# A change to a kernel

A Trainium2 kernel in Tile. Each change is traced through the code before it is run; then its result is given, and at the end why.

## The inputs

From the reference program:

~~~python
kernel_name = 'mk_adaln_attn_ffn_d1_seqx_r4_3b4c06'
~~~

The reference program's inputs, by name, type and shape:

~~~text
x: float32 [32, 64, 1024]
itok_B_0_2: int32 [32]
itok_B_0_7: int32 [32]
L0_cond_W: float32 [1024, 1024]
L0_cond_lora_A: float32 [5, 1024, 32]
L0_cond_lora_B_w: float32 [1024, 32]
L0_attn_w_qkv: float32 [1536, 1024]
L0_attn_b_qkv: float32 [1536]
L0_attn_w_o: float32 [1024, 1024]
L0_attn_b_o: float32 [1024]
L0_cond2_W: float32 [1024, 1024]
L0_cond2_Wr: float32 [8, 1024]
L0_cond2_A: float32 [8, 16, 1024]
L0_cond2_B: float32 [8, 1024, 16]
L0_ffn_W_base: float32 [1024, 1024]
L0_ffn_b_base: float32 [1024]
L0_ffn_W_router: float32 [8, 1024]
L0_ffn_A: float32 [8, 16, 1024]
L0_ffn_B: float32 [8, 1024, 16]
~~~

## The kernel

This version passes the check below. Parts that the changes do not touch are left out, as marked.

~~~python
import math
from contextlib import ExitStack
from functools import partial
import numpy as np
import concourse.bacc as bacc
import concourse.bass as bass
import concourse.tile as tile
from concourse import mybir
from concourse._compat import with_exitstack
from concourse.bass_utils import run_bass_kernel_spmd
F32 = mybir.dt.float32
I32 = mybir.dt.int32
# ... lines 13 to 15 left out
P = 128
D = 1024
KC = D // P
B, S = 32, 64
T = B * S
HD, NH, NKV = 32, 32, 8
E, R = 8, 16
NL, LR = 5, 32
TH = T // 2
BH = TH // S
NT = TH // P
NS = TH // 512
BS = 512 // S
WG = 256
NQ = D + 2 * NKV * HD
NF = D + E * R + E
# ... lines 32 to 64 left out
def block_kernel(ctx: ExitStack, tc: tile.TileContext, a, out: bass.AP):
    nc = tc.nc
    PSUM = bass.MemoryType.PSUM
    const = ctx.enter_context(tc.tile_pool(name="const", bufs=1))
    xp = ctx.enter_context(tc.tile_pool(name="xp", bufs=1))
    wp = ctx.enter_context(tc.tile_pool(name="wp", bufs=2))
    scratch = ctx.enter_context(tc.tile_pool(name="scratch", bufs=1, space=bass.MemoryType.DRAM))
# ... lines 72 to 78 left out
    def tmp(name):
        return tp.tile([P, 512], F32, tag="t", name=name)
    def small(name):
        return sm.tile([P, NT, E], F32, tag="small", name=name, bufs=12)
    late = {}
# ... lines 84 to 97 left out
    in_order.enter_context(
        tc.manual_schedule(
            engines={mybir.EngineType.SP, mybir.EngineType.PE, mybir.EngineType.DVE}
# ... lines 101 to 110 left out
    rows_of = const.tile([P, B], I32, tag="rows_of", name="rows_of")
# ... lines 112 to 129 left out
    H = KC // 2
# ... lines 131 to 167 left out
    def columns(name, pool, b, n, h=H):
        tiles = [pool.tile([P, h, 512], F32, tag=f"sum{j}", name=f"sum{j}_{name}") for j in range(4)]
# ... lines 170 to 178 left out
    class Group:
# ... lines 180 to 190 left out
        def right(self, x, kc):
# ... lines 192 to 196 left out
        def sum(self, x):
            return tmp(f"{self.name}_{x}")[:, : self.n]
        def mult(self, ps, left, right, first=False):
# ... lines 200 to 208 left out
        def more(self, ps, r, c):
# ... lines 210 to 215 left out
        def p1(self):
# ... lines 217 to 220 left out
        def p6(self):
            self.y, self.add01 = self.bank("y"), self.sum("u1")
            self.mult(self.y, "s2", "t2", True)
            nc.vector.tensor_add(self.add01, self.y, self.add10)
            self.tell(0, 1, self.add01)
        def p5(self):
            self.z = self.bank("z")
            self.mult(self.z, "s1", "t1", True)
            if not self.late:
                self.more(self.z, 1, 1)
        def p7(self):
            self.mult(self.y, "s3", "t3")
            self.add11 = self.sum("u2")
            nc.vector.tensor_add(self.add11, self.y, self.add10)
            self.tell(1, 1, self.add11)
        def out11(self):
            self.out(1, 1, self.z, self.add11)
        def p2(self):
            self.mult(self.x, "12", "21")
            if not self.late:
                self.out00()
        def out00(self):
            self.more(self.x, 0, 0)
            self.out(0, 0, self.x, None)
        def p3(self):
            self.mult(self.z, "s4", "22")
            self.more(self.z, 0, 1)
            self.out(0, 1, self.z, self.add01)
        def p4(self):
            self.mult(self.y, "22", "t4")
            if not self.late:
                self.out10()
        def out10(self):
            self.more(self.y, 1, 0)
            self.out(1, 0, self.y, self.add10)
        MAIN = ("p1", "p6", "p5", "p7", "out11", "p2", "p3", "p4")
        EARLY = ("p1", "p2", "p6", "p5", "p7", "out11", "p4", "p3")
        def main(self):
            for step in self.MAIN:
                getattr(self, step)()
        def early(self):
            for step in self.EARLY:
                getattr(self, step)()
    class Quarter(Group):
        def sum(self, x):
            if x != "u1":
                self.pair = tmp(f"{self.name}_{x}")
            at = self.n if x == "u1" else 0
            return self.pair[:, at : at + self.n]
        def begin(self):
            self.p1()
            self.p6()
        def middle(self):
            for step in (self.p5, self.p2, self.p7, self.out11):
                step()
        def end(self):
            self.p4()
            self.p3()
    SEVEN = (
        *(("p1", "11", "11"), ("p6", "s2", "t2"), ("p2", "12", "21"), ("p7", "s3", "t3")),
        *(("p5", "s1", "t1"), ("p3", "s4", "22"), ("p4", "22", "t4")),
    )
    PRIOR = {"p6": "a", "p2": "a", "p7": "b", "p3": "b", "p4": "c"}
    KEPT = {"p1": "a", "p6": "b", "p7": "c", "p5": "z"}
    OUT = {"p2": (0, 0), "p3": (0, 1), "p4": (1, 0), "p5": (1, 1)}
    class RankGroup(Group):
        def __init__(self, name, w, s, t, out, rank, z_bank=group_bank):
            super().__init__(name, w, s, t, out, late=True)
            self.rank, self.z_bank = rank, z_bank
        def rows(self, ps, r, c, at):
            lhs, rhs = self.rank(r, c, slice(at * LR, (at + 1) * LR))
            nc.tensor.matmul(ps, lhs, rhs, start=False, stop=True, skip_group_check=True)
        def p5(self):
            self.z = self.z_bank(f"{self.name}_z")[:, : self.n]
            self.mult(self.z, "s1", "t1", True)
        def last_rows(self):
            self.rows(self.z, 0, 1, 3)
        def out01(self):
            self.out(0, 1, self.z, self.add01)
        def together(self, held=None):
            for at, (ps, r, c) in enumerate(((self.x, 0, 0), (self.y, 1, 0), (self.z, 1, 1))):
                self.rows(ps, r, c, at)
            if held is not None:
                held.last_rows()
            self.out11()
            self.out(0, 0, self.x, None)
            if held is not None:
                held.out01()
        def p4(self):
            self.mult(self.y, "22", "t4")
            self.out(1, 0, self.y, self.add10)
        def p3(self):
            self.mult(self.z, "s4", "22")
        def main(self, begun=0, held=None):
            steps = (
                *(self.p1, self.p6, self.p5, self.p7, self.p2),
                *(lambda: self.together(held), self.p4, self.p3),
            )
            for step in steps[begun:]:
                step()
    def load_w(from_, name):
        w = wp.tile([P, KC, WG], F32, tag="w", name=f"w_{name}")
# ... lines 323 to 340 stand in the diff
        n = BS // len(tiles)
        ps = ps_tile(f"h_{hf}_{s}")
        rows = tmp(f"rows_{hf}_{s}")
        def half(i):
            for b in range(BS):
                for g in range(4):
                    kc = i * 4 + g
                    nc.tensor.matmul(
                        ps[g * LR : (g + 1) * LR, b * S : (b + 1) * S],
                        tiles[b // n][:, b % n, kc * LR : (kc + 1) * LR],
                        x[kc][:, (s * BS + b) * S : (s * BS + b + 1) * S],
# ... lines 352 to 355 left out
            if i == 1:
                nc.scalar.mul(rows, ps, 0.5)
        def stacked():
            ps = ps_tile(f"low_{hf}_{s}")
            nc.tensor.matmul(ps, stack, rows, start=True, stop=True)
            nc.scalar.copy(low[:, s * 512 : (s + 1) * 512], ps)
        return lambda: half(0), lambda: half(1), stacked
    def new_low(hf):
        return hp.tile([P, TH], F32, tag="hw", name=f"low_{hf}")
    later = []
    def done_later():
        while later:
            later.pop(0)()
    cqkv = scratch.tile([P, KC, NQ], F32, tag="cqkv", name="cqkv")
    cffn = scratch.tile([P, KC, NF], F32, tag="cffn", name="cffn")
    cf7 = scratch.tile([P, 7, 8, 2, 2, P], F32, tag="cf7", name="cf7")
    FACTORS = ("s1", "s2", "11", "21", "12", "22", "s3", "s4")
    b1q = const.tile([P, NQ], F32, tag="b1q", name="b1q")
    b1d = const.tile([P, 5, P], F32, tag="b1d", name="b1d")
    b2s = scratch.tile([P, NF], F32, tag="b2s", name="b2s")
    wos = scratch.tile([P, 8, 4, 2, P], F32, tag="wos", name="wos")
    def differences(dst, src, n):
# ... lines 378 to 384 stand in the diff
                for kc in range(KC):
                    nc.tensor.matmul(
# ... lines 387 to 393 stand in the diff
            banks = {at: ps_tile(f"{name}_{at}") for at in range(0, n, 512)}
            def stacked(at, rows):
                ps = ps_tile(f"{name}s_{at}")
                nc.tensor.matmul(ps, stack, rows, start=True, stop=True)
                nc.scalar.copy(dst[:, at : at + 512], ps)
            def half(i):
                for at, ps in banks.items():
                    for g in range(4):
                        kc = i * H + g
                        nc.tensor.matmul(
                            ps[g * LR : (g + 1) * LR], low[:, kc, :], right[:, kc, at : at + 512],
                            start=i == 0, stop=i == 1,
                        )
                    if i == 1:
                        rows = tmp(f"{name}o_{at}")
                        nc.scalar.copy(rows, ps)
                        later.append(lambda at=at, rows=rows: stacked(at, rows))
            return lambda: half(0), lambda: half(1)
        def halves(right, n):
            return lambda kc, c: right[:, kc, c * n // 2 : (c + 1) * n // 2]
        def sums_of(name, right, n):
            t = Columns(halves(right, n), n // 2, H, [None] * 4)
            def make(*which):
                for j in which:
                    s = gen.tile([P, H, 512], F32, tag=f"sum{j}", name=f"sum{j}_{name}")
                    t.tiles[j] = [s[:, kc, :] for kc in range(H)]
                    for kc in range(H):
                        t.make(kc, (j,))
            return t, make
        def multiply(
            name, inner, t, n, dst, at, diagonal=False, first=(), order=None, after={}, kept=None
        ):
            h = n // 2
            ws, groups = list(first), {}
            which = (0, 1, 2, 3) if kept is None else (0, 2, 1, 3)
            def load(g):
                while len(ws) <= min(g, 3):
                    ws.append(load_w(a[inner][which[len(ws)]], f"{name}{len(ws)}"))
            def out(g, r, c, ps, add):
                o = tmp(f"{name}{g}{r}{c}")[:, :h] if kept is None else kept(g, r, c)
                if add is None:
                    nc.scalar.copy(o, ps)
                else:
                    nc.vector.tensor_add(o, ps, add)
# ... lines 438 to 440 left out
                if kept is None:
                    nc.scalar.dma_start(dst[:, g + r * H, at + c * h : at + (c + 1) * h], o)
            done = list(order) if order is not None else [(0, step) for step in Group.EARLY]
            done += [(g, step) for g in range(done[-1][0] + 1, 4) for step in Group.MAIN]
            for g, step in done:
                if g not in groups:
                    load(g + 1)
                    s = weight_sums(ws[g], f"{name}{g}")
                    groups[g] = Group(f"{name}{g}", ws[g], s, t, partial(out, g))
                getattr(groups[g], step)()
                if (g, step) in after:
                    after[g, step](ws[g])
        wq = gen.tile([P, KC, D], F32, tag="right", name="wq")
        wkv = gen.tile([P, KC, NQ - D], F32, tag="wkv", name="wkv")
        w3 = gen.tile([P, KC, D], F32, tag="right", name="w3")
        w3x = gen.tile([P, KC, NF - D], F32, tag="w3x", name="w3x")
        b1 = gen.tile([P, KC, LR], F32, tag="b1", name="b1")
        w0, w1 = (wp.tile([P, KC, WG], F32, tag="w", name=f"w_cq{g}") for g in range(2))
        first_half, second_half = slice(0, H), slice(H, KC)
        outs = [slice(r * P, (r + 1) * P) for r in range(2)]
        nc.sync.dma_start(w0[:, first_half, outs[0]], a["w1"][0, :, first_half, outs[0]])
        for c in range(2):
            cols = slice(c * D // 2, (c + 1) * D // 2)
            for kc in range(H):
# ... lines 465 to 468 left out
        nc.sync.dma_start(w0[:, first_half, outs[1]], a["w1"][0, :, first_half, outs[1]])
        nc.sync.dma_start(w0[:, second_half], a["w1"][0, :, second_half])
        for kc in range(H, KC):
# ... lines 472 to 474 left out
        nc.sync.dma_start(cst, a["consts"])
        b1q_rows = rank_rows("b1q", b1, wq, D, b1q)
        t_cq = columns("cq", gen, halves(wq, D), 512)
        for j in range(3):
            for kc in range(H):
                t_cq.make(kc, (j,))
        t_ckv, make_ckv = sums_of("ckv", wkv, NQ - D)
        t_cf, make_cf = sums_of("cf", w3, D)
        first_pass = {}
# ... lines 484 to 490 stand in the diff
            first_pass["x"], first_pass["low"] = load_x(0), new_low(0)
        def first_ranks(s):
            *halves_of_ranks, stacked = ranks(0, s, first_pass["x"], first_pass[s], first_pass["low"])
            for step in halves_of_ranks:
                step()
            later.append(stacked)
            if s == 0:
                gather_first(1)
        def after_first_sum(w):
            done_later()
            for kc in range(H):
# ... lines 502 to 507 left out
        multiply(
            "cq", "w1", t_cq, D, cqkv, 0, first=(w0, w1),
            order=[
                *((0, "p1"), (1, "p1"), (0, "p2"), (1, "p2"), (0, "p6"), (0, "p5"), (0, "p7"), (1, "p6")),
                *((0, "out11"), (0, "p4"), (1, "p5"), (1, "p7"), (0, "p3"), (1, "out11"), (1, "p4"), (1, "p3")),
            ],
            after={
                (0, "p1"): lambda w: b1q_rows[0](),
                (0, "p2"): load_first,
                (0, "p6"): after_first_sum,
                (1, "p3"): load_kv,
                (2, "p7"): lambda w: first_ranks(0),
                (2, "p4"): lambda w: done_later(),
                (3, "p7"): lambda w: first_ranks(1),
                (3, "out11"): lambda w: make_ckv(0, 1, 2),
                (3, "p4"): lambda w: done_later(),
# ... lines 524 to 528 left out
        def load_w3(w):
            nc.sync.dma_start(w3, a["w3"][:, :, :D])
            nc.sync.dma_start(w3x, a["w3"][:, :, D:])
        multiply(
            "ckv", "w1", t_ckv, NQ - D, cqkv, D,
            after={
                (0, "p1"): lambda w: b1kv_rows[1](),
                (0, "p7"): lambda w: done_later(),
                (1, "p4"): load_w3,
                (3, "out11"): lambda w: make_cf(0, 1),
# ... lines 539 to 542 left out
        b2 = hp.tile([P, TH], F32, tag="hw", name="b2").rearrange("p (k o) -> p k o", o=P)
        nc.sync.dma_start(b2, a["b2"])
        def narrow(g, w):
            for r in range(2):
                ps = ps_tile(f"cx{g}{r}")
                for kc in range(KC):
                    nc.tensor.matmul(
                        ps[:, : NF - D], w[:, kc, r * P : (r + 1) * P], w3x[:, kc, :],
                        start=kc == 0, stop=kc == KC - 1,
                    )
                o = tmp(f"cx{g}{r}")[:, : NF - D]
                nc.scalar.copy(o, ps[:, : NF - D])
                nc.scalar.dma_start(cffn[:, (0, 2, 1, 3)[g] + r * H, D:], o)
        def wo_sums(*ns):
            for n in ns:
                wo = gen.tile([P, H, WG], F32, tag="w_os", name=f"w_os{n}")
                nc.sync.dma_start(wo, a["wo"][n % 4, :, n // 4 * H : (n // 4 + 1) * H, :])
                s = gen.tile([P, 4, 2, P], F32, tag="s_os", name=f"s_os{n}")
                weight_sums(wo, None, s)
                nc.gpsimd.dma_start(wos[:, n], s)
        cf = gen.tile([P, 2, 2, 2, 512], F32, tag="wkv", name="cf")
        at_of = {left: n for n, (_, left, _) in enumerate(SEVEN)}
        def block_of(left):
            r, k = int(left[0]) - 1, int(left[1]) - 1
# ... lines 567 to 580 stand in the diff
            a11, a21, a12, a22 = (pairs(v)[:, i] for v in x for i in range(2))
            s, t = (tmp(f"cft{kappa}{left}{i}") for i in range(2))
            s1, s2, s3, s4 = (pairs(v)[:, i] for v in (s, t) for i in range(2))
            nc.vector.tensor_add(s1, a21, a22)
            nc.vector.tensor_sub(s2, s1, a11)
            nc.vector.tensor_sub(s3, a11, a21)
            nc.vector.tensor_sub(s4, a12, s2)
            for at, two in enumerate((s, *x, t)):
                nc.sync.dma_start(
# ... lines 590 to 624 stand in the diff
                (0, "p1"): lambda w: (low_rows("b2x", b2, w3x, NF - D, b2s[:, D:]), wo_sums(0)),
                (0, "p7"): lambda w: wo_sums(1),
# ... lines 627 to 648 stand in the diff
    def load_late():
        nc.sync.dma_start(late["logits"][:, :, E : 2 * E], cffn[:, :, NF - E :])
    def gates_of(n, hf, lgv, more):
        nm = f"r{n}_{hf}"
        def wide(v):
            return v.unsqueeze(2).to_broadcast([P, NT, E])
        def one(name):
            return sm.tile([P, NT], F32, tag="one", name=f"{name}{nm}", bufs=10)
        em = em8.unsqueeze(1).to_broadcast([P, NT, E])
        l1 = small(f"l1{nm}")
        nc.vector.tensor_add(l1, lgv, more)
        def first_max(lv, k):
            m = one(f"m{k}")
            nc.vector.tensor_reduce(m, lv, AX.X, ALU.max)
            eq = small(f"eq{k}{nm}")
            nc.vector.tensor_tensor(eq, lv, wide(m), ALU.is_equal)
            nc.vector.tensor_mul(eq, eq, em)
            i = one(f"i{k}")
            nc.vector.tensor_reduce(i, eq, AX.X, ALU.min)
            oh = small(f"oh{k}{nm}")
            nc.vector.tensor_tensor(oh, em, wide(i), ALU.is_equal)
# ... lines 670 to 672 left out
        nc.vector.scalar_tensor_tensor(l2, oh1, -3e38, l1, ALU.mult, ALU.add)
        m2, oh2 = first_max(l2, 2)
        e = one("e")
        nc.vector.tensor_sub(e, m2, m1)
        nc.scalar.activation(e, e, AF.Exp)
        g1 = one("g1")
        nc.vector.tensor_scalar(g1, e, 0.5, 0.5, ALU.mult, ALU.add)
        nc.vector.reciprocal(g1, g1)
        g2 = one("g2")
        nc.vector.tensor_mul(g2, g1, e)
        nc.vector.tensor_mul(oh1, oh1, wide(g1))
        nc.vector.tensor_mul(oh2, oh2, wide(g2))
        nc.vector.tensor_add(oh1, oh1, oh2)
        gates = late["pool"].tile([P, NT, E, R], F32, tag="gates", name=f"gates{nm}")
        nc.gpsimd.tensor_copy(gates, oh1.unsqueeze(3).to_broadcast([P, NT, E, R]))
        return gates
    def gates_turned(n, hf, gates):
        nm, turned = f"r{n}_{hf}", []
        for s in range(NS):
            gp = ps_tile(f"gp{nm}_{s}")
            for i in range(4):
                nc.tensor.transpose(
                    gp[:, i * P : (i + 1) * P],
                    gates[:, s * 4 + i, :, :].rearrange("p e r -> p (e r)"),
                    ident,
                )
            gs = tmp(f"gs{nm}_{s}")
            nc.scalar.copy(gs, gp)
            turned.append(gs)
        return turned
    def scaled(n, hf, h, gs):
        nm = f"r{n}_{hf}"
        both = hp.tile([P, TH], F32, tag="hw", name=f"hw{nm}")
        hw = [both[:, s * 512 : (s + 1) * 512] for s in range(NS)]
        for s in range(NS):
            nc.vector.tensor_mul(hw[s], h[s], gs[s])
# ... lines 709 to 734 stand in the diff
            return low.rearrange("p (b c t) -> p b c t", c=2, t=S)[:, :, c, :]
        k = act.tile([P, 2, BH, S], F32, tag="k", name=f"k_{hf}")
        v = act.tile([P, NT, NKV * HD], F32, tag="v", name=f"v_{hf}")
        def rope(oc, s, raw):
            bs = slice(s, BH, 2)
            dst = q[:, oc // 4, bs, oc % 4, :] if oc < KC else k[:, oc - KC, bs, :]
            c3 = cos.unsqueeze(1).to_broadcast([P, BS, S])
            s3 = sin.unsqueeze(1).to_broadcast([P, BS, S])
            t2 = tmp(f"t2_{hf}_{oc}_{s}")
            rv, t2v = by_sequence(raw), by_sequence(t2)
            nc.vector.stream_shuffle(t2, raw, [i ^ 1 for i in range(32)])
            nc.gpsimd.tensor_mul(rv, rv, c3)
            nc.vector.tensor_mul(t2v, t2v, s3)
            rotated()
            unfinished.append((dst, rv, t2v))
        unfinished = []
        def rotated():
# ... lines 752 to 758 stand in the diff
                oc = 2 * g + r
                raw = tmp(f"raw_{hf}_{oc}_{c}")
                bias = bqk[:, oc : oc + 1]
                if add is None:
                    nc.scalar.activation(raw, ps, AF.Identity, bias=bias)
                else:
                    nc.vector.scalar_tensor_tensor(raw, ps, bias, add, ALU.add, ALU.add)
                rope(oc, c, raw)
            def rank(r, c, rows):
                b = b1d[rows, g, :] if (r, c) == (0, 1) else b1q[rows, (2 * g + r) * P : (2 * g + r + 1) * P]
                return b, low_half(c)[rows]
            return RankGroup(f"qk{hf}{g}", w, weight_sums(w, f"qk{hf}{g}"), xt, out, rank, z_bank)
        begun = {}
        def v_ranks(*ts):
            for at, t in enumerate(ts):
                begun[t] = group_bank(f"v_{hf}_{t}")[:, :WG]
                rows = slice(at * LR, (at + 1) * LR)
                nc.tensor.matmul(
                    begun[t],
                    low[rows, t * P : (t + 1) * P],
                    b1q[rows, 5 * WG :],
# ... lines 780 to 783 left out
        def v_mult(t):
            for kc in range(KC):
                nc.tensor.matmul(
# ... lines 787 to 790 left out
                    stop=kc == KC - 1,
                    skip_group_check=True,
                )
        def v_out(t):
            nc.vector.tensor_add(v[:, t, :], begun.pop(t), bv)
        def scores(u):
            g, b0 = u // 4, u % 4 * 4
            sc = [ps_tile(f"sc_{hf}_{u}_{j}") for j in range(4)]
            for n in range(8):
                mp, b = n // 4, b0 + n % 4
                for j in range(4):
                    rows = slice(j * HD, (j + 1) * HD)
                    nc.tensor.matmul(
                        sc[j][:, n * S : (n + 1) * S],
                        q[rows, g, b, 2 * mp : 2 * mp + 2, :].rearrange("p m t -> p (m t)"),
                        k[rows, g, b, :],
# ... lines 807 to 811 left out
        def per_key(v):
            return v.rearrange("p (n t) -> p n t", t=S)
        def wide(v):
            return v.unsqueeze(2).to_broadcast([P, 8, S])
        def masked(u, sc=None, js=range(4)):
            sc = sc or scores(u)
            for j in js:
                e = ep.tile([P, 512], F32, tag="e", name=f"e_{hf}_{u}_{j}")
                nc.vector.tensor_add(
                    per_key(e), per_key(sc[j]), mask.unsqueeze(1).to_broadcast([P, 8, S])
                )
                units.setdefault(u, []).append(e)
        def maxima(u, js=range(4)):
            for j in js:
                ev = per_key(units[u][j])
                top = sm.tile([P, 8], F32, tag="top", name=f"top_{hf}_{u}_{j}", bufs=6)
                nc.vector.tensor_reduce(top, ev, AX.X, ALU.max)
                nc.gpsimd.tensor_sub(ev, ev, wide(top))
        def normalised(u):
            for e in units[u]:
                nc.scalar.activation(e, e, AF.Exp, scale=SCALE)
            for two in range(2):
                tot = sm.tile([P, 2, 8], F32, tag="tot", name=f"tot_{hf}_{u}_{two}", bufs=4)
                es = [per_key(e) for e in units[u][2 * two : 2 * two + 2]]
                for i in range(2):
                    nc.vector.tensor_reduce(tot[:, i], es[i], AX.X, ALU.add)
                nc.vector.reciprocal(tot, tot)
                for i in range(2):
                    nc.gpsimd.tensor_mul(es[i], es[i], wide(tot[:, i]))
        def turned(u):
            turned = []
            for j, e in enumerate(units.pop(u)):
                pt = ps_tile(f"pt_{hf}_{u}_{j}")
                for n in range(4):
                    nc.tensor.transpose(pt[:, n * P : (n + 1) * P], e[:, n * P : (n + 1) * P], ident)
                ws = wsp.tile([P, 512], F32, tag="ws", name=f"ws_{hf}_{u}_{j}")
                nc.scalar.copy(ws, pt)
                turned.append(ws)
            return turned
        def values(u, turned, bank=ps_tile):
            g, b0 = u // 4, u % 4 * 4
            av = [bank(f"av_{hf}_{u}_{b}") for b in range(2)]
            for i in range(2):
                for j in range(4):
                    for b in range(2):
                        rows, head = slice(b * S, (b + 1) * S), 4 * g + j
                        nc.tensor.matmul(
                            av[b][j * HD : (j + 1) * HD, i * 256 : (i + 1) * 256],
                            v[rows, b0 // 2 + i, head * HD : (head + 1) * HD],
                            turned[j][rows].rearrange("p (m i q) -> p i m q", m=2, i=2)[:, i],
# ... lines 862 to 869 left out
        pair = qk_pair(4)
# ... lines 871 to 880 left out
        for g in (0, 1):
            held, pair = pair, qk_pair(g, (ps_tile, group_bank)[g])
# ... lines 883 to 897 left out
        def o_sums(G, tiles, u0, u1):
            b0, b1 = 2 * (u0 % 4), 2 * (u1 - 1) % 8 + 2
# ... lines 900 to 907 left out
        def o_pairs(G, p, ws, t, banks):
# ... lines 909 to 911 left out
            def group(i):
# ... lines 913 to 917 left out
                def out_o(r, c, ps, add):
                    xo = x_half(g + r * H, c)
                    bias = bo[:, g + r * H : g + r * H + 1]
                    to, more = (xo, xo) if last or add is None else (by_sequence(add), by_sequence(add))
# ... lines 922 to 928 left out
            return [group(i) for i in range(2)]
        with tc.manual_schedule():
            rotated()
            pair, held = qk_pair(2), None
            for u in range(2):
                g = pair
                g.p1()
                g.p6()
# ... lines 937 to 943 left out
                g.p7()
                g.p2()
                normalised(u)
                g.together(held)
                if u == 0:
                    held, pair = g, qk_pair(3, ps_tile)
                else:
                    wv = load_w(cqkv[:, :, 5 * WG :], f"v{hf}")
                g.p4()
                g.p3()
# ... lines 954 to 958 left out
            pools.close()
            wsp = scoped(f"ws{hf}", 4)
            sums = scoped(f"sums_o{hf}")
            t0 = [sums.tile([P, 2, 512], F32, tag=f"sum{j}", name=f"sum{j}_o{hf}0") for j in range(4)]
# ... lines 963 to 989 left out
            for u in range(4, 8):
                o = pairs[u - 4]
                ws = turned(u)
                o.p1()
# ... lines 994 to 1000 left out
                o.p6()
# ... lines 1002 to 1006 left out
                o.p7()
                if u < 6:
                    masked(u + 2, sc, range(2, 4))
                o.out11()
                o.p2()
# ... lines 1012 to 1016 left out
                o.p4()
                if u < 6:
                    maxima(u + 2, range(2, 4))
                o.p3()
            o_sums(1, t1, 7, 8)
            ot = Columns(o_columns(1), 512, 2, t1)
            wo1 = o_load(1, 1)
            pairs = o_pairs(1, 0, wo0, ot, (group_bank, ps_tile))
            pools.close()
            yp = scoped(f"sums_y{hf}", side="right")
            xt = columns(f"y{hf}", yp, x_half, 512)
            for p in range(2):
                for step in ("p1", "p6", "p5", "p7", "p2", "out11", "p4", "p3"):
                    for o in pairs:
                        getattr(o, step)()
                    if p == 1 and step in ("p5", "out11"):
# ... lines 1033 to 1038 stand in the diff
        b3 = fp.tile([P, D], F32, tag="b3", name=f"b3_{hf}")
        nc.sync.dma_start(b3, a["b3"])
        bd = fp.tile([P, 2, 10, P], F32, tag="bd", name=f"bd_{hf}")
        for kc in range(2, H):
            xt.make(kc)
        def right_of(right):
            if right[0] == "t":
                t = xt.whole[1 if right == "t4" else int(right[1]) - 1]
                return lambda kc, c: t[:, kc, c * 256 : (c + 1) * 256]
            k, c0 = int(right[0]) - 1, int(right[1]) - 1
            return lambda kc, c: x_half(k * H + kc, c0)[:, c * 4 : c * 4 + 4]
        def inner_columns(n):
            right = SEVEN[n][2]
            s = wp.tile([P, 2, 4, 2, P], F32, tag="s", name=f"s_f{hf}{n}")
            s = s.rearrange("p a b c o -> p (a b c o)").rearrange("p (j k o) -> p j k o", j=4, k=2)
            t = Columns(right_of(right), 256, 2, [[s[:, j, kc, :] for kc in range(2)] for j in range(4)])
            if right[0] == "t":
                whole = xt.whole[1 if right == "t4" else int(right[1]) - 1]
# ... lines 1057 to 1068 left out
        def logit_rows(c):
            rows = ps_tile(f"lgrows_{hf}_{c}")
            for kc in range(KC):
                at = kc % 4 * 32
                nc.tensor.matmul(
                    rows[at : at + 32],
                    late["logits"][:, kc, :],
# ... lines 1076 to 1079 left out
            rs = tmp(f"lgs_{hf}_{c}")
            nc.scalar.copy(rs, rows)
# ... lines 1082 to 1092 left out
        w = wp.tile([P, KC, WG], F32, tag="w", name=f"w_h{hf}")
# ... lines 1094 to 1096 left out
        def out_h(r, c, ps, add):
            h[r, c] = tmp(f"h{hf}{r}{c}")
            if add is None:
                nc.scalar.copy(h[r, c], ps)
            else:
                nc.vector.tensor_add(h[r, c], ps, add)
        experts_b = (b2f, b3)
        for i, b in enumerate(experts_b):
            bc = b[:, :D].rearrange("p (o c) -> p o c", c=P)
            nc.gpsimd.tensor_sub(bd[:, i, 0:4], bc[:, 0:4], bc[:, 4:8])
            nc.gpsimd.tensor_sub(bd[:, i, 4:6], bc[:, 0:2], bc[:, 2:4])
            nc.gpsimd.tensor_sub(bd[:, i, 6:8], bc[:, 4:6], bc[:, 6:8])
            nc.gpsimd.tensor_sub(bd[:, i, 8:10], bd[:, i, 4:6], bd[:, i, 6:8])
        hw, acc, ring = {}, {}, []
        def accumulator(x):
            pool, tag = {"a": (yp, "sum3"), "b": (fp, "b"), "c": (yp, "sum3"), "z": (yp, "sum2")}[x]
            acc[x] = pool.tile([P, 4, 512], F32, tag=tag, name=f"{x}_f{hf}")
        def quarter(n, q):
            step, _, _ = SEVEN[n]
            if len(ring) < 2:
                ring.append(wp.tile([P, KC, WG], F32, tag="w", name=f"w_f{hf}{q}"))
            w = ring[q].rearrange("p s (k o) -> p s k o", o=P)
            for part in (slice(0, 3), slice(4, 8)):
                nc.sync.dma_start(
                    w[:, part].rearrange("p s k o -> p (s k) o"),
                    cf7[:, n, part, :, q].rearrange("p s k o -> p (s k) o"),
                )
            prior, kept = acc.get(PRIOR.get(step)), acc.get(KEPT.get(step))
            r, c = OUT.get(step, (None, None))
            outs = {}
            def part(t, m, half):
                return t[:, 2 * q + m, half * 256 : (half + 1) * 256]
# ... lines 1129 to 1135 stand in the diff
                if kept is not None:
                    if add is None:
                        nc.scalar.copy(part(kept, m, half), ps)
                    else:
                        nc.vector.tensor_add(part(kept, m, half), ps, add)
# ... lines 1141 to 1148 stand in the diff
                    nc.scalar.dma_start(out[oc, :, hf, c, :], outs[m])
            def extra(m, half):
                differs = (m, half) == (0, 1)
                for i, b in enumerate(experts_b):
                    if step == "p3":
                        lhs = bd[:, i, 8 + q if differs else q + 2 * m]
                    elif differs:
                        lhs = bd[:, i, 4 + 2 * r + q]
                    else:
                        oc = 4 * r + q + 2 * m
                        lhs = b[:, oc * P : (oc + 1) * P]
                    yield lhs, hw[i][c][:, half * 256 : (half + 1) * 256]
            group = Quarter(
                f"f{hf}{n}{q}",
                {name: w[:, i] for i, name in enumerate(FACTORS)},
                None, ts[n], out_f, extra if step in OUT else None, known, (group_bank, ps_tile)[q],
            )
            group.n_q = n, q
            return group
        def finish(group):
            group.end()
            n, q = group.n_q
            if SEVEN[n][0] == "p5":
                for m in range(2):
                    z, b, oc = (acc[x][:, 2 * q + m] for x in "zb"), None, 4 + q + 2 * m
                    z, b = z
                    nc.gpsimd.tensor_add(b, b, z)
                    o = tmp(f"o_{hf}_{oc}_1")
                    nc.vector.scalar_tensor_tensor(
# ... lines 1178 to 1184 stand in the diff
            for c in range(2):
                logits(c, rs[c])
            lgv = lg[:, : NT * 2 * E].rearrange("p (t n e) -> p t n e", n=2, e=E)
            lg3 = small(f"lg3_{hf}")
            nc.vector.tensor_copy(lg3, lgv[:, :, 1, :])
            gates2 = gates_of("2", hf, lgv[:, :, 0, :], lbias[:, hf * NT : (hf + 1) * NT, :])
            for step in ("p2", "p6", "p5", "p7", "out11"):
                getattr(group, step)()
            ts[0] = inner_columns(0)
            gs = gates_turned("2", hf, gates2)
            group.p4()
            group.p3()
            hw[0] = scaled("2", hf, [h[0, c] for c in range(2)], gs)
            last = None
            for n in range(7):
                step = SEVEN[n][0]
                if step in KEPT:
                    accumulator(KEPT[step])
                if n == 4:
# ... lines 1204 to 1223 stand in the diff
                                ps[:, t * E : (t + 1) * E],
                                hw[0][t // 4][:, t % 4 * P : (t % 4 + 1) * P],
                                b2f[:, NF - E :],
                                start=True,
                                stop=True,
                            )
                        gates3 = gates_of("3", hf, ps[:, : NT * E].rearrange("p (t e) -> p t e", e=E), lg3)
                        for c in range(2):
# ... lines 1232 to 1238 stand in the diff
        pools.close()
def _paired(w):
    return w.reshape(KC, P, 2, 4, P).transpose(3, 1, 0, 2, 4).reshape(4, P, KC, 2 * P)
def _chunked(w):
    return w.reshape(KC, P, -1).transpose(1, 0, 2)
def _by_member(w):
    s = w.shape[1:]
    return w.reshape(2, 4, 4, HD, *s).swapaxes(1, 2).reshape(-1, *s)
def kernel(
# ... lines 1248 to 1266 left out
):
    n = np.asarray
    wqkv, bqkv = n(L0_attn_w_qkv), n(L0_attn_b_qkv)
    rows = [_by_member(wqkv[:D]), wqkv[D:]]
    bias = np.concatenate([_by_member(bqkv[:D]), bqkv[D : D + 256], n(L0_attn_b_o), n(L0_ffn_b_base)])
    arrays = {
# ... lines 1273 to 1275 left out
        "index": np.concatenate(
            [
                np.tile(n(itok_B_0_2), (P, 1)),
                n(itok_B_0_7).reshape(2, 4, 2, 2).transpose(2, 0, 3, 1).reshape(2, B // 2).repeat(S, 0),
# ... lines 1280 to 1282 left out
        "xT": n(x).reshape(T, D).T.reshape(KC, P, T),
        "w1": _paired(n(L0_cond_W)),
        "a1": n(L0_cond_lora_A).reshape(NL, KC, P, LR).transpose(0, 2, 1, 3).reshape(NL * P, KC * LR),
        "b1": _chunked(n(L0_cond_lora_B_w)),
        "wqkv": _chunked(np.concatenate(rows).T),
# ... lines 1288 to 1291 left out
        "b2": _chunked(n(L0_cond2_B).transpose(1, 0, 2).reshape(D, E * R)),
        "w3": _chunked(
# ... lines 1294 to 1305 left out
    out = nc.dram_tensor("outT", (KC, P, 2, 2, 512), F32, kind="ExternalOutput").ap()
# ... lines 1307 to 1309 left out
    o = n(r.results[0]["outT"]).reshape(D, 2, 2, BS, S)
    return np.ascontiguousarray(o.transpose(1, 3, 2, 4, 0)).reshape(B, S, D)
~~~

## The check

Each version is built for the chip and then run in the instruction-level simulator with its race detector on. The run must end, and the outputs must be finite and agree with the reference within bounds. A version can fail by a data race, a semaphore race, a deadlock, NaN or inf, wrong values, a read of memory that it has not written, or a refusal by the build. The simulator fills memory that was never written with NaN and refuses most reads of bytes that still belong to an earlier tile. Tile gives a tile its slot at its first write; tiles of one tag take their slots in the order in which the code first writes them, while other ready work may be reordered; a deadlock over slots is found when the kernel is built.

## Change 1, to the kernel above

~~~diff
--- before.py
+++ after.py
@@ -323,18 +323,16 @@
         nc.sync.dma_start(w, from_)
         return w
     hp = ctx.enter_context(tc.tile_pool(name="hp", bufs=2))
-    def gathered(hf, s, new, n):
+    def gather(to, at):
+        nc.gpsimd.indirect_dma_start(
+            to, None, a["a1"], bass.IndirectOffsetOnAxis(ap=rows_of[:, at : at + 1], axis=0)
+        )
+    def gathered(s, new, n):
         tiles = []
         for b0 in range(0, BS, n):
-            t = new(f"a1_{hf}_{s}_{b0}")
+            t = new(f"a1_0_{s}_{b0}")
             for b in range(n):
-                at = hf * BH + s * BS + b0 + b
-                nc.gpsimd.indirect_dma_start(
-                    t[:, b, :],
-                    None,
-                    a["a1"],
-                    bass.IndirectOffsetOnAxis(ap=rows_of[:, at : at + 1], axis=0),
-                )
+                gather(t[:, b, :], s * BS + b0 + b)
             tiles.append(t)
         return tiles
     def ranks(hf, s, x, tiles, low):
@@ -378,7 +376,7 @@
         v = src[:, : n * 2 * P].rearrange("p (g r o) -> p g r o", r=2, o=P)
         nc.gpsimd.tensor_sub(dst, v[:, :, 0, :], v[:, :, 1, :])
     with tc.tile_pool(name="gen", bufs=1) as gen:
-        def low_rows(name, low, right, n, dst):
+        def low_rows(name, low, right, n, dst, rows=None):
             for at in range(0, n, 512):
                 m = min(512, n - at)
                 ps = ps_tile(f"{name}_{at}")
@@ -387,7 +385,7 @@
                         ps[:, :m], low[:, kc, :], right[:, kc, at : at + m],
                         start=kc == 0, stop=kc == KC - 1,
                     )
-                rows = tmp(f"{name}o_{at}")
+                rows = tmp(f"{name}o_{at}") if rows is None else rows
                 nc.scalar.copy(rows[:, :m], ps[:, :m])
                 nc.scalar.dma_start(dst[:, at : at + m], rows[:, :m])
         def rank_rows(name, low, right, n, dst):
@@ -484,7 +482,7 @@
         def gather_first(s):
             tags = iter(("w_os", "s_os"))
             first_pass[s] = gathered(
-                0, s, lambda name: gen.tile([P, 4, KC * LR], F32, tag=next(tags), name=name), 4
+                s, lambda name: gen.tile([P, 4, KC * LR], F32, tag=next(tags), name=name), 4
             )
         def load_first(w):
             b1q_rows[1]()
@@ -567,14 +565,10 @@
             return [cf[:, i, k, r, :] for i in range(2)]
         sums_of_cf = {}
         def level_one(kappa, j, x, y, op):
-            if kappa == 1 and j == 1:
-                wide = gen.tile([P, H, 512], F32, tag="sum0", name="cfs1")
-                spare.extend(wide[:, i, :] for i in range(4))
-            s = [spare.pop() if spare else tmp(f"cfs{kappa}{j}{i}") for i in range(2)]
+            s = [tmp(f"cfs{kappa}{j}{i}") for i in range(2)]
             for i in range(2):
                 op(s[i], x[i], y[i])
             sums_of_cf[j] = s
-        spare = []
         def level_two(kappa, left, x):
             def pairs(v):
                 return v.rearrange("p (s o) -> p s o", s=2)
@@ -590,35 +584,29 @@
                     cf7[:, at_of[left], 2 * at : 2 * at + 2, kappa].rearrange("p s q o -> p s (q o)"),
                     pairs(two),
                 )
-        def levels(kappa):
+        def levels(kappa, step):
             s = sums_of_cf
             v = nc.vector
             one, two = partial(level_one, kappa), partial(level_two, kappa)
             b11, b12, b21, b22 = (block_of(x) for x in ("11", "12", "21", "22"))
-            return [
-                lambda: one(1, b21, b22, v.tensor_add),
-                lambda: two("22", b22),
-                lambda: two("s1", s[1]),
-                lambda: one(2, s[1], b11, v.tensor_sub),
-                lambda: two("s2", s[2]),
-                lambda: one(3, b11, b21, v.tensor_sub),
-                lambda: two("11", b11),
-                lambda: one(4, b12, s[2], v.tensor_sub),
-                lambda: two("12", b12),
-                lambda: two("s3", s[3]),
-                lambda: two("s4", s[4]),
-            ]
-        steps = levels(0)
-        def next_steps(n, *more):
-            def do(w):
-                for _ in range(n):
-                    steps.pop(0)()
-                for step in more:
-                    step(w)
-            return do
+            if step == "out11":
+                two("22", b22)
+            elif step == "p2":
+                two("11", b11)
+            elif step == "p3":
+                one(3, b11, b21, v.tensor_sub)
+                two("s3", s[3])
+                one(1, b21, b22, v.tensor_add)
+                two("s1", s[1])
+            else:
+                one(2, s[1], b11, v.tensor_sub)
+                two("s2", s[2])
+                one(4, b12, s[2], v.tensor_sub)
+                two("s4", s[4])
+                two("12", b12)
         def first_w(w):
             narrow(2, w)
-            first_pass["w"] = load_w(cqkv[:, :, 4 * WG : 5 * WG], "qk04")
+            first_pass["w4"] = load_w(cqkv[:, :, 4 * WG : 5 * WG], "qk04")
         multiply(
             "cf", "w2", t_cf, D, None, 0, diagonal=True, kept=lambda g, r, c: cf[:, g % 2, r, c, :],
             after={
@@ -627,22 +615,25 @@
                 (0, "p3"): lambda w: (narrow(0, w), wo_sums(2)),
                 (1, "p6"): lambda w: wo_sums(3),
                 (1, "p7"): lambda w: wo_sums(4),
-                (1, "p4"): lambda w: (narrow(1, w), wo_sums(5)),
-                (2, "p1"): next_steps(2),
-                (2, "p6"): next_steps(2, lambda w: wo_sums(6)),
-                (2, "p7"): next_steps(1),
-                (2, "out11"): next_steps(2),
-                (2, "p2"): next_steps(2),
-                (2, "p3"): next_steps(1, lambda w: wo_sums(7)),
-                (2, "p4"): next_steps(1, first_w),
-                (3, "p4"): lambda w: narrow(3, w),
+                (1, "out11"): lambda w: levels(0, "out11"),
+                (1, "p2"): lambda w: levels(0, "p2"),
+                (1, "p3"): lambda w: levels(0, "p3"),
+                (1, "p4"): lambda w: (levels(0, "p4"), narrow(1, w)),
+                (2, "p6"): lambda w: wo_sums(5),
+                (2, "p7"): lambda w: wo_sums(6),
+                (2, "p3"): lambda w: wo_sums(7),
+                (2, "p4"): first_w,
+                (3, "out11"): lambda w: levels(1, "out11"),
+                (3, "p2"): lambda w: levels(1, "p2"),
+                (3, "p3"): lambda w: levels(1, "p3"),
+                (3, "p4"): lambda w: (levels(1, "p4"), narrow(3, w)),
             },
         )
+        b2f_rows = gen.tile([P, 2, 512], F32, tag="w3x", name="b2f_rows")
         for half in range(2):
             at = slice(half * 512, (half + 1) * 512)
-            low_rows(f"b2f{half}", b2, w3[:, :, at], 512, b2s[:, at])
-        for step in levels(1):
-            step()
+            low_rows(f"b2f{half}", b2, w3[:, :, at], 512, b2s[:, at], b2f_rows[:, half])
+        first_pass["w0"] = load_w(cqkv[:, :, :WG], "qk00")
     late["logits"] = const.tile([P, KC, 32], F32, tag="wr", name="wr")
     nc.sync.dma_start(late["logits"], a["wr2"])
     in_order.close()
@@ -709,26 +700,26 @@
         return hw
     def scoped(name, bufs=1, side="left"):
         return pools.enter_context(tc.tile_pool(name=name, bufs=bufs, side=side, reuse_waits="tile"))
+    def new_q(hf):
+        return scoped(f"q{hf}").tile([P, 2, BH, 4, S], F32, tag="q", name=f"q_{hf}")
     for hf in range(2):
         x = first_pass["x"] if hf == 0 else load_x(hf)
         def x_half(kc, c, x=x):
             return x[kc].rearrange("p (b c t) -> p b c t", c=2, t=S)[:, :, c, :]
-        pools = ExitStack()
-        qp = scoped(f"q{hf}")
+        if hf == 0:
+            pools = ExitStack()
+            q = new_q(0)
+        else:
+            pools, q = next_pools, next_q
         act = scoped(f"act{hf}")
         ep = scoped(f"e{hf}", 8)
         attention, pools = pools, ExitStack()
         xt = all_column_sums(f"x{hf}", scoped(f"sums_x{hf}"), x_half, 512)
-        q = qp.tile([P, 2, BH, 4, S], F32, tag="q", name=f"q_{hf}")
         if hf == 0:
             low = first_pass["low"]
         else:
-            low = new_low(hf)
             a1 = q[:, 1].rearrange("p b m t -> p b (m t)")
-            tiles = []
-            for s in range(NS):
-                with tc.issue_after(late[f"gather{s}"].ins):
-                    tiles += gathered(hf, s, lambda name: a1[:, s * BS : (s + 1) * BS], BS)
+            tiles = [a1[:, s * BS : (s + 1) * BS] for s in range(NS)]
             steps = [ranks(hf, s, x, tiles[s : s + 1], low) for s in range(NS)]
             first_halves, second_halves, sums = zip(*steps)
         def low_half(c, low=low):
@@ -752,7 +743,7 @@
             while unfinished:
                 nc.vector.tensor_add(*unfinished.pop())
         def qk_pair(g, z_bank=group_bank):
-            w = first_pass.pop("w", None)
+            w = first_pass.pop(f"w{g}", None)
             if w is None:
                 w = load_w(cqkv[:, :, g * WG : (g + 1) * WG], f"qk{hf}{g}")
             def out(r, c, ps, add):
@@ -1033,6 +1024,13 @@
                         xt.make(("p5", "out11").index(step))
                 pairs = o_pairs(1, 1, wo1, ot, (group_bank, ps_tile))
             attention.close()
+        gathers = []
+        if hf == 0:
+            ffn_pools, pools = pools, ExitStack()
+            next_q = new_q(1)
+            next_pools, pools = pools, ffn_pools
+            for b in range(BH):
+                gathers.append(partial(gather, next_q[:, 1, b].rearrange("p m t -> p (m t)"), BH + b))
         late["pool"] = fp = scoped(f"ffn{hf}", side="right")
         b2f = fp.tile([P, NF], F32, tag="b2f", name=f"b2f_{hf}")
         nc.sync.dma_start(b2f, b2s)
@@ -1129,7 +1127,7 @@
             def known(m, half, add):
                 if prior is not None:
                     to = part(prior if kept is None else kept, m, half)
-                    late["sum"] = nc.gpsimd.tensor_add(to, part(prior, m, half), add)
+                    nc.gpsimd.tensor_add(to, part(prior, m, half), add)
             def out_f(m, half, ps, add):
                 if prior is not None:
                     add = part(prior if kept is None or add is None else kept, m, half)
@@ -1141,8 +1139,10 @@
                     return
                 oc = 4 * r + q + 2 * m
                 both = m in outs
+                if not outs and q:
+                    outs["pair"] = fp.tile([P, 2, 512], F32, tag="gates", name=f"o_{hf}_{step}")
                 if not both:
-                    outs[m] = tmp(f"o_{hf}_{oc}_{c}")
+                    outs[m] = outs["pair"][:, m] if q else tmp(f"o_{hf}_{oc}_{c}")
                 o = outs[m][:, half * 256 : (half + 1) * 256]
                 nc.vector.scalar_tensor_tensor(o, ps, bb[:, oc : oc + 1], add, ALU.add, ALU.add)
                 if both:
@@ -1178,7 +1178,7 @@
                         o, z, bb[:, oc : oc + 1], acc["c"][:, 2 * q + m], ALU.add, ALU.add
                     )
                     nc.scalar.dma_start(out[oc, :, hf, 1, :], o)
-        with tc.manual_schedule(engines={mybir.EngineType.PE}):
+        with tc.manual_schedule(engines={mybir.EngineType.PE, mybir.EngineType.Pool}):
             rs = [logit_rows(c) for c in range(2)]
             group = Group(f"h{hf}", w, weight_sums(w, f"h{hf}"), xt, out_h)
             group.p1()
@@ -1204,20 +1204,19 @@
                     for kc in range(H):
                         t = by_sequence(xt.whole[1][:, kc, :])
                         nc.vector.tensor_sub(t, x_half(H + kc, 0), t)
-                for q in range(2):
-                    if (n, q) == (3, 0):
-                        late["gather0"] = late["sum"]
-                    if (n, q) == (5, 0):
-                        late["gather1"] = late["sum"]
-                    group = quarter(n, q)
+                for r in range(2):
+                    group = quarter(n, r)
                     group.begin()
+                    for _ in range((0, 2, 2, 2, 5, 3, 2)[n]):
+                        if gathers:
+                            gathers.pop(0)()
                     if last is not None:
                         finish(last)
                     group.middle()
-                    if q == 0 and n < 6:
+                    if r == 0 and n < 6:
                         ts[n + 1] = inner_columns(n + 1)
                     last = group
-                    if (n, q) == (0, 0):
+                    if (n, r) == (0, 0):
                         ps = ps_tile(f"lgx_{hf}")
                         for t in range(NT):
                             nc.tensor.matmul(
@@ -1232,7 +1231,7 @@
                             ps = ps_tile(f"hx_{hf}_{c}")
                             nc.tensor.matmul(ps, b2f[:, D : D + P], hw[0][c], start=True, stop=True)
                             nc.vector.tensor_add(h[1, c], h[1, c], ps)
-                    if (n, q) == (1, 0):
+                    if (n, r) == (1, 0):
                         gs = gates_turned("3", hf, gates3)
                         hw[1] = scaled("3", hf, [h[1, c] for c in range(2)], gs)
             finish(last)
~~~

### Trace

1. The hunks, in order.
 - `gather(to, at)` is split out of `gathered`, which loses `hf` (gpsimd indirect DMA, `rows_of`, `a["a1"]`).
 - `low_rows` takes an optional `rows` buffer.
 - `gather_first` calls the new `gathered`.
 - `level_one` loses `spare` (tag `sum0`) and uses `tmp`. `levels` becomes four named steps over `cf`, and the `after` tables change.
 - `b2f_rows` uses gen tag `w3x`; `first_pass["w0"]` uses wp tag `w`.
 - In the `hf` loop, q comes from `new_q`, and q for the second half is made early. `low = new_low(hf)` and the gathers of half 1 go away.
 - `qk_pair` pops `w{g}`.
 - After `attention.close()` a pool for `next_q` opens and 16 gathers are queued.
 - `late["sum"]` goes; `outs["pair"]` uses fp tag `gates`.
 - Pool joins the manual schedule; the quarter loop variable becomes `r` and issues gathers.

2. `low_rows`: `rows = tmp(...) if rows is None else rows` rebinds the parameter, so a second trip would reuse the first buffer. The visible calls have n = NF - D = 8*16+8 = 136 and n = 512, one trip each. The operand `b2f_rows[:, half]` is [P, 512] in SBUF, written by the scalar copy and then read by the scalar-queue DMA. Closed by `for at in range(0, n, 512)`.

3. `b2f_rows` is 2*512*4 = 4096 B on tag `w3x`, whose other tile is 8*136*4 = 4352 B. The last visible reader of `w3x` is `narrow(3, w)` at (3, "p4"), before the first write of `b2f_rows`. It takes the slot after that release.

4. `levels`: does each step read only finished blocks? `block_of` returns `cf[:, i, k, r, :]`, and `kept` writes `cf[:, g % 2, r, c, :]`. "22" is (1,1), written at `out11`; "11" is (0,0), at `p2`. "21" is k=0, r=1, that is (0,1), at `p3`; "12" is (1,0), at `p4`. MAIN runs out11, p2, p3, p4. In the p3 branch `one(3, b11, b21)` and `one(1, b21, b22)` have their blocks. In the p4 branch s[1] comes from p3, s[2] is made before `one(4, b12, s[2])`, and s[3] was used inside p3. The calls for kappa 0 sit at g = 1, for kappa 1 at g = 3, after both members of each pair. Closed. The ring depth of tag `t` is in a line left out.

5. wp tag `w`: `load(g + 1)` has loaded the fourth cf weight by group 2, then comes `w_qk04` at (2, "p4"), then `w_qk00` after the multiply. At (2, "p4") group 2's weight can retire after its last reader `first_w`→`narrow(2, w)`, and after group 3 the other slot frees for `w_qk00`. `pair = qk_pair(4)` pops `w4`, and the loop over `(0, 1)` pops `w0`. Names and order agree.

6. The q tiles: `new_q(1)` is [P, 2, 16, 4, 64], 32 KiB. Its pool opens on the left after `attention.close()`, while the FFN pools use the right. The ExitStack swap leaves `pools` as the FFN set, and half 1 starts from `next_pools`. The total cannot be formed from the printed pools.

7. Gathers: `next_q[:, 1, b]` flattened is 256 elements, equal to KC*LR = 8*32. The index column is BH + b = 16 + b; the old one was `hf * BH + s * BS + b0 + b`, the same values. Per quarter the tuple gives 0,2,2,2,5,3,2, twice per n: after n = 1, 4; n = 2, 8; n = 3, 12; n = 4 takes the last 4. All 16 are issued. Half 1 reads `a1[:, s * BS : (s + 1) * BS]`, the same bytes through the same tile `q = next_q`. Who overwrites `q`? The loop variable is now `r`, so it does not. Closed.

8. `outs["pair"]` is [P, 2, 512], 4096 B; the gates tile is 8*8*16*4 = 4096 B. `gates3` is last read by `gates_turned("3", ...)` at (1, 0). The first pair write is in n = 2, since n = 0 is p1 and n = 1 is p6, both outside OUT. `both = m in outs` compares m with 0 and 1, so the string key does not disturb it. Closed.

9. `low` in half 1. The if branch has `low = first_pass["low"]`; the else branch now assigns `a1`, `tiles`, `steps` and never `low`. The diff prints this region without a gap. `ranks(hf, s, x, tiles[s : s + 1], low)` therefore gets what the name held in half 0: the tile `low_0`. Python raises nothing, because `low` is a local of `block_kernel`. In half 1 `nc.scalar.copy(low[:, s * 512 : (s + 1) * 512], ps)` writes `low_0`, and `low_half` and `v_ranks` read it. The values would be right if that tile kept its bytes.

10. What does that longer life cost in slots? Pool `hp` has `bufs=2`; all its visible tiles have tag `hw`: `low_0`, `b2`, `hwr2_0`, `hwr3_0`, and then those of half 1. A tile's release depends on all its accessors, and `low_0` now has accessors in half 1. Walk by first write:
 - `low_0` takes slot 0.
 - `b2` takes slot 1; its last reader is `low_rows(f"b2f{half}", b2, ...)`, so slot 1 frees.
 - `hwr2_0`, from `scaled("2", 0, ...)`, takes slot 1.
 - `hwr3_0`, from `scaled("3", 0, ...)` at (n, r) = (1, 0), needs a slot. Slot 0 is held by `low_0`, slot 1 by `hwr2_0`.

11. Can `hwr2_0` retire before `hwr3_0` is written? `extra` runs `for i, b in enumerate(experts_b)` and yields `hw[i][c]`, so from n = 2 on it reads `hw[0]` and `hw[1]` for every output. The readers of `hw[0]` in those products come after the `hw[1]` write in code order. The PE order is fixed by `tc.manual_schedule(engines={PE, Pool})`, and each group interleaves the two reads. So `hwr2_0` needs products that sit behind or among ones waiting for `hwr3_0`.

12. Can `low_0` retire first? Its half-1 writes follow `rows`, made from products of half 1's `x` with the gathered factors. On the PE those come after the quarters: their banks come from `ps_tile`, as those of the quarters with q = 1 do, and tiles of one tag take their slots in the order of first writes. The second q gathers also sit in the ordered Pool stream among those quarters. The quarters need `hw[1]`, so neither holder can release first. In the passing code, `low_0` ended with half 0's attention and `hwr3_0` took slot 0, while `new_low(1)` took a slot freed after the FFN. Deleting that one line closes the cycle.

13. Pool in the manual order: the `known` additions, the gates copy and the gathers follow code order, and each producer appears earlier in the code. No second cycle appears there.

14. Ranking. The reuse of `low_0` across halves, with `bufs=2` and two `hw` tiles alive together, makes a slot wait that holds on every schedule, and slot cycles are found at build time, before any value or stale read. If a tile were instead released by rotation, the same line would show as a read of another tile's bytes; the release rule on all accessors favours the cycle. The forecast is a deadlock over the `hw` slots when `hwr3_0` is to be first written.

Verdict before the run: it deadlocks (chance of passing: 4 in 100).

### Result

The version deadlocked.

~~~text
DeadlockException: Deadlock detected!
Tile x4_1_4143 (needed by I-4151, InstDMACopy from kernel.py::95) is waiting for a slot of tag 'x4' of pool 'xp' (bufs=1); all of that tag's slots are held by x4_0_205.
Tile x5_1_4144 (needed by I-4152, InstDMACopy from kernel.py::95) is waiting for a slot of tag 'x5' of pool 'xp' (bufs=1); all of that tag's slots are held by x5_0_206.
Tile x6_1_4145 (needed by I-4153, InstDMACopy from kernel.py::95) is waiting for a slot of tag 'x6' of pool 'xp' (bufs=1); all of that tag's slots are held by x6_0_207.
Tile x7_1_4146 (needed by I-4154, InstDMACopy from kernel.py::95) is waiting for a slot of tag 'x7' of pool 'xp' (bufs=1); all of that tag's slots are held by x7_0_208.
Tile w_qk14_4190 (needed by I-4191, InstDMACopy from kernel.py::323) is waiting for a slot of tag 'w' of pool 'wp' (bufs=2); all of that tag's slots are held by w_f00_3451, w_f01_3529.
Tile hwr3_0_3619 (needed by I-3620, InstTensorTensor from kernel.py::699) is waiting for a slot of tag 'hw' of pool 'hp' (bufs=2); all of that tag's slots are held by hwr2_0_3447, low_0_217.
Tile s_f04_3799 (needed by I-3800, InstTensorTensor from kernel.py::148) is waiting for a slot of tag 's' of pool 'wp' (bufs=2); all of that tag's slots are held by s_f02_3596, s_f03_3702.
If the tiles on a line above must be live at the same time, raise bufs= for their tag or give some of them another tag.
  line 1306, in kernel: with tile.TileContext(nc) as tc:
~~~

## Trying a fix

Steps 9 to 12 found this fault: `hwr3_0_3619` waits for tag `hw` of pool `hp` (bufs=2), held by `hwr2_0_3447` and by `low_0_217`, which half 1 still uses. Half 1 needs its own tile from `new_low(hf)` again.

~~~diff
--- before.py
+++ after.py
@@ -719,4 +719,5 @@
             low = first_pass["low"]
         else:
+            low = new_low(hf)
             a1 = q[:, 1].rearrange("p b m t -> p b (m t)")
             tiles = [a1[:, s * BS : (s + 1) * BS] for s in range(NS)]
~~~

With `low_1` as a separate tile, the accessors of `low_0` end with half 0's attention, so `hwr3_0` gets its slot and `low_1` later takes one freed by the FFN. The early gathers into `next_q` stay. The count of `hw` tiles live together stays at two. What remains open is a fault that the build error hid: the ordered Pool stream or the shared `gates` tag. The space total rests on left-out lines. Chance of passing: 85 in 100.

The patched version passed the check.

The pass confirms that a separate `low` tile for half 1 ends the cycle and that the space, the ordered Pool stream and the shared `gates` tag, left open by the forecast, stop nothing in this check; the patched version was not run on a chip. The patch cures the fault and takes back only the deletion of `low = new_low(hf)`: the early `next_q` and its 16 gathers stay.

## Why change 1 failed

By the description of Tile, a tile takes its slot at its first write and frees it only after all its accessors. Before the change, `low = new_low(hf)` rebound the name in half 1, so the accessors of `low_0` ended with half 0's attention. Both `hw` slots were then left to the two scaled tiles of the feed-forward part.

On a chip. The build stops while the instructions are being ordered, so no program exists and nothing reaches a chip.

The trace in hindsight. The forecast of a deadlock was right, and steps 9 to 12 decide it. The result settles step 14's alternative of release by rotation: the slot stayed held. Step 12 argued from PE order; the message adds that four `x` tiles of half 1 were also waiting, a link that the step left out. Step 4 left the ring depth of tag `t` to a line not printed, and step 6 could not total the space; the patched version passed with both as they were. Step 13's "No second cycle appears there" looked only at where producers stand, not at tile slots on the ordered Pool queue. The error message could not test it, but the pass of the patched version, with the same Pool order, bears out its conclusion.

To carry over. When a change deletes a per-iteration tile allocation in an unrolled loop, check whether the same name still reaches the previous iteration's tile. If it does, recount the slots of that tag over the longer life, against tiles that must be alive together.
